# A change to a kernel

A Trainium2 kernel in raw Bass. Each change is traced through the code before it is run; then its result is given, and at the end why.

## The inputs

From the reference program:

~~~python
kernel_name = 'mk_seq_preln_d1_jaxref_r8_926a77'
_drawn_inputs = setup_inputs
def setup_inputs(seed: int=0):
    np.random.seed(seed)
    _w = jnp.asarray
    def _L0_attn_setup():
        import jax, jax.numpy as jnp
        import numpy as np
        HIDDEN = 256
        HEADS = 32
        HEAD_DIM = HIDDEN // HEADS
        MAX_POS = 64
        TABLE = 2 * MAX_POS - 1
        def _rel_bias(rel_pos, seq_len):
            pos = jnp.arange(seq_len)
            rel = pos[None, :] - pos[:, None] + (MAX_POS - 1)
            rel = jnp.clip(rel, 0, TABLE - 1)
            return rel_pos[rel].mean(axis=-1)
        key = jax.random.key(seed)
        k = jax.random.split(key, 6)
        B, S = (16, 64)
        return {'hidden_states': jax.random.normal(k[0], (B, S, HIDDEN), dtype=jnp.float32), 'wq': jax.random.normal(k[1], (HIDDEN, HIDDEN), dtype=jnp.float32) * 0.02, 'wk': jax.random.normal(k[2], (HIDDEN, HIDDEN), dtype=jnp.float32) * 0.02, 'wv': jax.random.normal(k[3], (HIDDEN, HIDDEN), dtype=jnp.float32) * 0.02, 'wo': jax.random.normal(k[4], (HIDDEN, HIDDEN), dtype=jnp.float32) * 0.02, 'rel_pos': jax.random.normal(k[5], (TABLE, HEAD_DIM), dtype=jnp.float32)}
    _L0_attn_in = _L0_attn_setup()
    def _L0_ffn_setup():
        import jax, jax.numpy as jnp
        import numpy as np
        GROUP_SIZE = 64
        def ternary_quant(w_fp32, g=GROUP_SIZE):
            w = w_fp32.astype(jnp.bfloat16)
            w_g = w.reshape(-1, g)
            scale = jnp.clip(jnp.mean(jnp.abs(w_g), axis=-1, keepdims=True), 1e-08, None)
            q = jnp.clip(jnp.round(w_g / scale), -1, 1)
            w_hat = (q * scale).reshape(w.shape)
            return w + jax.lax.stop_gradient(w_hat - w)
        def rms_norm(x):
            eps = jnp.finfo(x.dtype).eps.astype(jnp.float32)
            xf = x.astype(jnp.float32)
            inv = jax.lax.rsqrt(jnp.mean(xf * xf, axis=-1, keepdims=True) + eps)
            return (xf * inv).astype(x.dtype)
        key = jax.random.key(seed)
        k1, k2, k3 = jax.random.split(key, 3)
        B, S, D = (2, 256, 256)
        H = 4 * D
        x = jax.random.normal(k1, (B, S, D), dtype=jnp.float32).astype(jnp.bfloat16)
        w_gate_up = jax.random.normal(k2, (2 * H, D), dtype=jnp.float32) * 0.02
        w_proj = jax.random.normal(k3, (D, H), dtype=jnp.float32) * 0.02
        return {'x': x, 'w_gate_up': w_gate_up, 'w_proj': w_proj}
    _L0_ffn_in = _L0_ffn_setup()
    _d = {'L0_attn_hidden_states': _L0_attn_in['hidden_states'], 'L0_attn_wq': _L0_attn_in['wq'], 'L0_attn_wk': _L0_attn_in['wk'], 'L0_attn_wv': _L0_attn_in['wv'], 'L0_attn_wo': _L0_attn_in['wo'], 'L0_attn_rel_pos': _L0_attn_in['rel_pos'], 'L0_ffn_w_gate_up': _L0_ffn_in['w_gate_up'], 'L0_ffn_w_proj': _L0_ffn_in['w_proj']}
    _x0 = _d['L0_attn_hidden_states']
    _d['L0_attn_hidden_states'] = jax.random.normal(jax.random.fold_in(jax.random.key(seed), 1), (8, 512, 256), dtype=_x0.dtype)
    del _x0
    return _d
def setup_inputs(seed=0):
    import zlib
    import numpy as np
    out = dict(_drawn_inputs(seed))
    spreads = {}
    factors = {'L0_attn_wq': 8.0,
     'L0_attn_wk': 8.0,
     'L0_attn_wv': 8.0,
     'L0_attn_wo': 8.0,
     'L0_attn_rel_pos': 8.0}
    for name, (base, spread) in spreads.items():
        noise = np.random.default_rng([zlib.crc32(name.encode()), seed]).standard_normal(out[name].shape)
        drawn = base * np.exp(spread * noise) if base else spread * noise
        out[name] = jnp.asarray(drawn.astype(out[name].dtype))
    for name, factor in factors.items():
        out[name] = (out[name] * factor).astype(out[name].dtype)
    return out
~~~

## The kernel

This version passes the check below. Parts that the changes do not touch are left out, as marked.

~~~python
import concourse.bass as bass
from concourse import mybir
from contextlib import ExitStack
F32 = mybir.dt.float32
BF16 = mybir.dt.bfloat16
F16 = mybir.dt.float16
ALU = mybir.AluOpType
ACT = mybir.ActivationFunctionType
AX = mybir.AxisListType
P = 128
B, S, D = 8, 512, 256
H, HD = 32, 8
T = S // P
C = D // P
GH = 4
GB = H // GH
NG = B * GB
BY_DVE = GH - 1
NBUF = 4
MAX_POS = 64
TABLE = 2 * MAX_POS - 1
KB = S // 32
NEAR = 160
EXT = 1024
PARTS = 3
QK_ROWS = 6 * HD
FAR_ROWS = PARTS * KB
S_ROWS = QK_ROWS + FAR_ROWS
ALL_ROWS = S_ROWS + PARTS
VW = 2 * HD
FF = 4 * D
FT = 2 * FF // P
QG = 64
LN_EPS = 1e-5
RMS_EPS = 1.1920928955078125e-07
UP = 256.0
NT = B * T
FIRST_BANKS = (0, 1, 4, 5)
R0 = S - MAX_POS
N_GU = FT // 4
def span(eng, count, step, body):
    for u in range(step):
        body(0, u)
    with eng.Fori(1, count // step - 1) as q:
        for u in range(step):
            body(q, u)
    for u in range(step):
        body(count // step - 1, u)
def least(q, step, u, n):
    return q * step + u >= n if isinstance(q, int) else True
def below(q, step, u, n, count):
    return q * step + u + n < count if isinstance(q, int) else True
def make_link(eng, s_own):
    count = [0]
    marks = {}
    def mark(ins, what):
        count[0] += 1
        ins.then_inc(s_own, 1)
        marks[what] = count[0]
    def landed(what):
        eng.wait_ge(s_own, marks[what])
    def link(ins):
        mark(ins, "")
        landed("")
    def reset():
        eng.sem_clear(s_own)
        count[0] = 0
    return link, reset, mark, landed
def build(nc, x, wq_t, wk_t, wv_t, wo_t, rel, rel_rev, w_gu, w_p, eye, anti, hot_c, far_hi, far_lo, key_rows, out):
    with ExitStack() as ctx:
        def sb(name, shape, dt=F32):
            return ctx.enter_context(nc.sbuf_tensor(name, shape, dt))
        def scratch(name, shape, dt):
            return nc.dram_tensor(name, shape, dt).ap()
# ... lines 75 to 91 left out
        d["ps"] = ctx.enter_context(nc.psum_tensor("ps", [P, 8, S], F32))
        with ExitStack() as inner:
            d["v_all"] = inner.enter_context(nc.sbuf_tensor("v_all", [P, NG, T, GH * HD], F32))
            d["q_op"] = inner.enter_context(nc.sbuf_tensor("q_op", [P, NBUF, GH, S], BF16))
            d["k_op"] = inner.enter_context(nc.sbuf_tensor("k_op", [P, NBUF, GH, S], BF16))
            d["ops_in"] = [inner.enter_context(nc.semaphore(f"ops_in{u}")) for u in range(NBUF)]
            d["parts_out"] = [inner.enter_context(nc.semaphore(f"parts_out{a}")) for a in range(4)]
            d["rows_in"] = inner.enter_context(nc.semaphore("rows_in"))
# ... lines 100 to 103 left out
            with nc.Block() as block:
                @block.sync
                def _(sp):
                    sync(sp)
                @block.gpsimd
                def _(pool):
                    gpsimd(pool)
                @block.vector
                def _(dve):
                    vector(dve)
                @block.scalar
                def _(act):
                    scalar(act)
                @block.tensor
                def _(pe):
                    tensor(pe)
    return nc
def window(kt):
    return max(0, P * kt - 64), min(S, P * kt + P + 64)
def strip(kb):
    lo, hi = max(0, kb - 2) * 32, min(KB, kb + 3) * 32
    return lo, hi, lo - 32 * (kb - 2)
def load_operands(sp, d, g, u):
    row = 0
    for i, n in enumerate((3, 2, 1)):
        sp.dma_start(d["q_op"][row:row + HD * n, u].rearrange("r h s -> r (h s)"),
                     d["q_parts"][g, 0:n].rearrange("a (r h) s -> (a r) (h s)", h=GH)
                     ).then_inc(d["ops_in"][u], 16)
        sp.dma_start(d["k_op"][row:row + HD * n, u].rearrange("r h s -> r (h s)"),
                     d["k_parts"][g, i].rearrange("(r h) s -> r (h s)", h=GH).unsqueeze(0)
                     .broadcast_to([n, HD, GH * S])).then_inc(d["ops_in"][u], 16)
        row += HD * n
def build_projections(nc, d, x, wq_t, wk_t, wv_t, wo_t, rel, rel_rev, w_gu, w_p, eye, anti, hot_c,
                      far_hi, far_lo, key_rows):
    ps, v_all = d["ps"], d["v_all"]
    WB = 3 * D
    NQ = WB // QG
    with ExitStack() as ctx:
        def sb(name, shape, dt=F32):
            return ctx.enter_context(nc.sbuf_tensor(name, shape, dt))
        def sem(name):
            return ctx.enter_context(nc.semaphore(name))
# ... lines 146 to 155 left out
        ext_scr = nc.dram_tensor("ext_scr", [1, EXT], F32).ap()
        ext_parts_scr = nc.dram_tensor("ext_parts_scr", [PARTS, EXT], BF16).ap()
        ends_scr = nc.dram_tensor("ends_scr", [2, PARTS], F32).ap()
# ... lines 159 to 171 left out
        far_rows = sb("far_rows", [FAR_ROWS, S], BF16)
# ... lines 173 to 199 left out
        parts_ready = sem("parts_ready")
        parts_out, rows_in = d["parts_out"], d["rows_in"]
        v_done = sem("v_done")
        v_copied = sem("v_copied")
# ... lines 204 to 210 left out
        far_ready = sem("far_ready")
# ... lines 212 to 216 left out
        HALF = (EXT - P) // 4
# ... lines 218 to 226 left out
        with nc.Block() as block:
            @block.sync
            def _(sp):
                def load(q, u):
                    b = 2 * q + u
                    if least(q, 2, u, 2):
                        sp.wait_ge(xn_ready, b - 1)
                    sp.dma_start(x_sb[:, u, :, :], x[b].rearrange("(t p) d -> p t d", p=P)).then_inc(x_done[u], 16)
                def load_raw(q, u):
                    b = 2 * q + u
                    if least(q, 2, u, 2):
                        sp.wait_ge(raw_parts, 3 * (b - 1))
                    sp.dma_start(w_raw[:, u, 0:2 * D].rearrange("p (n d) -> p n d", n=2),
                                 w_gu[bass.ds(2 * P * b, 2 * P), :].rearrange("(n p) d -> p n d", p=P)
                                 ).then_inc(raw_in[u], 16)
                    sp.dma_start(w_raw[:, u, 2 * D:WB], w_p[P * u:P * u + P, bass.ds(D * q, D)]
                                 ).then_inc(raw_in[u], 16)
# ... lines 244 to 251 left out
                for dst, src in ((anti32, anti), (hot32, hot_c), (far_h, far_hi), (far_l, far_lo),
                                 (keys32, key_rows)):
                    sp.dma_start(dst[:], src).then_inc(rel_in, 16)
                load_raw(0, 1)
                def shifted_rows():
                    sp.wait_ge(ext_ready, 1)
                    sp.dma_start(ext_scr, ext[:]).then_inc(ext_out, 16)
                    sp.dma_start(ext_parts_scr.unsqueeze(0), ext_parts[:]).then_inc(ext_out, 16)
                    sp.dma_start(ends_scr.unsqueeze(0), ends[:]).then_inc(ext_out, 16)
                    sp.wait_ge(ext_out, 48)
                    sp.dma_start(toep[:], bass.AP(ext_scr.tensor, 0, [[1, P], [1, EXT - P]])).then_inc(toep_in, 16)
                    for a in range(PARTS):
                        sp.dma_start(d["near_t"][32 * a:32 * a + 32, :],
                                     bass.AP(ext_parts_scr.tensor, a * EXT + R0 - 32, [[1, 32], [1, NEAR]])
                                     ).then_inc(toep_in, 16)
                        for e in range(2):
                            sp.dma_start(end_cols[KB * a:KB * a + KB, e:e + 1],
                                         ends_scr[e:e + 1, a:a + 1].broadcast_to([KB, 1])).then_inc(toep_in, 16)
                def static_rows():
                    sp.wait_ge(far_ready, 1)
                    n = NBUF * GH
                    for op, lo, rows in ((d["q_op"], QK_ROWS, far_rows), (d["k_op"], QK_ROWS, keys)):
                        hi = lo + rows.shape[0]
                        sp.dma_start(op[lo:hi].rearrange("r u h s -> r (u h) s"),
                                     rows[:].unsqueeze(1).broadcast_to([hi - lo, n, S])).then_inc(rows_in, 16)
                def body(q, u):
                    b = 2 * q + u
                    if below(q, 2, u, 2, B):
                        load(q + 1, u)
                    if isinstance(q, int) and b >= B - 2:
                        for a in range(4):
                            sp.wait_ge(parts_out[a], 16 * PARTS)
                        load_operands(sp, d, b - (B - 2), b - (B - 2))
                    for a in range(4):
                        scr = (d["q_parts"], d["k_parts"])[a // 2]
                        g = GB * b + 4 * (a % 2)
                        sp.wait_ge(parts_ready, 4 * b + a + 1)
                        for i in range(PARTS):
                            sp.dma_start(scr[bass.ds(g, 4), i].rearrange("g r s -> g (r s)"),
                                         split[:, a, i, :]).then_inc(parts_out[a], 16)
                    if below(q, 2, u, 2, B):
                        load_raw(q + 1, u)
                    if isinstance(q, int) and b == 0:
                        shifted_rows()
                    if isinstance(q, int) and b == 1:
                        static_rows()
                span(sp, B, 2, body)
            @block.gpsimd
            def _(pool):
                link, reset, _, _ = make_link(pool, pool_own)
                nc.gpsimd.memset(consts[:, 0, :], -0.5)
                link(nc.gpsimd.memset(consts[:, 1, :], LN_EPS))
                nc.gpsimd.memset(d["bias_q"][:], 0.0).then_inc(bias_zero, 1)
                def roots(q, u):
                    pool.wait_ge(var_ready, 2 * q + u + 1)
                    link(nc.gpsimd.tensor_tensor(var_eps[:], mean_var[:, :, 1], consts[:, 1, :], ALU.add))
                    nc.gpsimd.tensor_tensor(rstd[:], var_eps[:], consts[:, 0, :], ALU.pow).then_inc(rstd_ready, 1)
                def ternary(q, u):
                    b = 2 * q + u
                    pool.wait_ge(sign_ready, b + 1)
                    if least(q, 2, u, 1):
                        pool.wait_ge(hat_ready, b)
                    link(nc.gpsimd.tensor_tensor(w_hat[:].rearrange("p (g e) -> p g e", e=QG),
                                                 w_keep[:].rearrange("p (g e) -> p g e", e=QG),
                                                 w_scale[:].unsqueeze(2).broadcast_to([P, NQ, QG]), ALU.mult))
                    link(nc.gpsimd.tensor_tensor(w_dif[:], w_hat[:], w_bf[:, u], ALU.subtract))
                    nc.gpsimd.tensor_tensor(d["w_hat_gu"][:, bass.ds(2 * b, 2), :],
                                            w_bf[:, u, 0:2 * D].rearrange("p (n d) -> p n d", n=2),
                                            w_dif[:, 0:2 * D].rearrange("p (n d) -> p n d", n=2), ALU.add)
                    nc.gpsimd.tensor_tensor(d["w_hat_p"][:, u, bass.ds(D * q, D)], w_bf[:, u, 2 * D:WB],
                                            w_dif[:, 2 * D:WB], ALU.add).then_inc(hat_ready, 1)
                roots(0, 0)
                def body(q, u):
                    reset()
                    if below(q, 2, u, 1, B):
                        roots(q + u, 1 - u)
                    ternary(q, u)
                span(pool, B, 2, body)
            @block.vector
            def _(dve):
                link, reset, mark, landed = make_link(dve, own)
                def moments(q, u):
                    b = 2 * q + u
                    if least(q, 2, u, 1):
                        dve.wait_ge(xn_ready, b)
                    dve.wait_ge(x_done[u], 16 * q + 16)
                    for t in range(T):
                        last = nc.vector.bn_stats(stats[:, t, :], x_sb[:, u, t, :])
                    link(last)
# ... lines 341 to 362 left out
                def far_bias():
                    dve.wait_ge(id_in, 16)
                    nc.vector.tensor_copy(d["id_16"][:], d["id32"][:])
                    nc.vector.tensor_copy(d["hot"][:], hot32[:])
                    nc.vector.tensor_copy(keys[:], keys32[:])
                    nc.vector.tensor_copy(d["id_bf"][:], d["id32"][:])
                    dve.wait_ge(toep_in, n_toep)
                    link(nc.vector.tensor_scalar(far_h[:], far_h[:], end_cols[:, 0:1], None, ALU.mult))
                    nc.vector.scalar_tensor_tensor(out=far_rows[:], in0=far_l[:], scalar=end_cols[:, 1:2],
                                                   in1=far_h[:], op0=ALU.mult, op1=ALU.add).then_inc(far_ready, 1)
                def g3(a):
                    return a.rearrange("p (g e) -> p g e", e=QG)
                def col(a):
                    return a.unsqueeze(2).broadcast_to([P, NQ, QG])
                def split_qk(q, u, a, step):
                    v, gain = a % 2, (HD ** -0.5, 1.0)[a // 2]
                    if step == 0:
                        dve.wait_ge(head_part, 4 * (2 * q + u) + a + 1)
                        mark(nc.vector.scalar_tensor_tensor(out=rest[:, v, :], in0=ps[:, 2 + a, :], scalar=gain,
                                                            in1=split[:, a, 0, :], op0=ALU.mult,
                                                            op1=ALU.subtract), "rest")
                    elif step == 1:
                        landed("rest")
                        mark(nc.vector.tensor_copy(split[:, a, 1, :], rest[:, v, :]), "second part")
                    else:
                        landed("second part")
                        nc.vector.tensor_tensor(split[:, a, 2, :], rest[:, v, :], split[:, a, 1, :],
                                                ALU.subtract).then_inc(parts_ready, 1)
# ... lines 391 to 405 left out
                    elif step == 3:
                        landed("edge")
                        mark(nc.vector.tensor_tensor(g3(w_big[:]), g3(w_abs[:]), col(w_edge[:]), ALU.is_gt), "big")
                    else:
                        landed("big")
                        nc.vector.tensor_tensor(w_keep[:], w_big[:], w_sgn[:], ALU.mult).then_inc(sign_ready, 1)
                moments(0, 0)
                norm(0, 0)
                bias_means()
                def body(q, u):
                    if not (isinstance(q, int) and q == 0 and u == 0):
                        reset()
                    more = below(q, 2, u, 1, B)
                    if more:
                        moments(q + u, 1 - u)
                    if least(q, 2, u, 1):
                        dve.wait_ge(parts_ready, 4 * (2 * q + u))
                    if more:
                        step_of_signs = lambda step: signs(q, u, step)
                    else:
                        step_of_signs = lambda step: None
                        for step in range(5):
                            signs(q, u, step)
                    split_qk(q, u, 0, 0)
                    step_of_signs(0)
                    split_qk(q, u, 0, 1)
                    step_of_signs(1)
                    split_qk(q, u, 0, 2)
                    if more:
                        norm(q + u, 1 - u)
                    split_qk(q, u, 1, 0)
                    step_of_signs(2)
                    split_qk(q, u, 1, 1)
                    step_of_signs(3)
                    split_qk(q, u, 1, 2)
                    dve.wait_ge(parts_ready, 4 * (2 * q + u) + 1)
                    split_qk(q, u, 2, 0)
                    step_of_signs(4)
                    split_qk(q, u, 2, 1)
                    dve.wait_ge(parts_ready, 4 * (2 * q + u) + 2)
                    split_qk(q, u, 3, 0)
                    split_qk(q, u, 2, 2)
                    split_qk(q, u, 3, 1)
                    split_qk(q, u, 3, 2)
                    if isinstance(q, int) and 2 * q + u == 1:
                        far_bias()
                span(dve, B, 2, body)
                dve.wait_ge(v_copied, T * B)
                nc.vector.memset(ps[:, 6, :], 0.0)
            @block.scalar
            def _(act):
                def copy_T(q, u):
                    b = 2 * q + u
                    for c in range(C):
                        act.wait_ge(xT_done, 2 * b + c + 1)
                        nc.scalar.copy(xnT[:, u, c, :], ps[:, c, :]).then_inc(xT_copied, 1)
                def raw(q, u):
                    b = 2 * q + u
                    act.wait_ge(raw_in[u], 32 * q + 32)
                    if least(q, 2, u, 1):
                        act.wait_ge(sign_ready, b)
                    if least(q, 2, u, 2):
                        act.wait_ge(hat_ready, b - 1)
                    nc.scalar.copy(w_bf[:, u], w_raw[:, u, :]).then_inc(raw_parts, 1)
                    nc.scalar.activation(w_abs[:], w_raw[:, u, :], ACT.Abs).then_inc(raw_parts, 1)
                    nc.scalar.activation(w_sgn[:], w_raw[:, u, :], ACT.Sign).then_inc(raw_parts, 1)
                def bias_rows(step):
                    left, middle, right = slice(0, R0), slice(R0, R0 + TABLE), slice(R0 + TABLE, EXT)
                    if step == 0:
                        act.wait_ge(beta_ready, 1)
                        nc.scalar.copy(ext[:, left], beta[:, 0, 0:1].broadcast_to([1, R0]))
                        nc.scalar.copy(ext[:, middle], beta[:, 0, :])
                        nc.scalar.copy(ext[:, right], beta[:, 0, TABLE - 1:TABLE].broadcast_to([1, EXT - R0 - TABLE]))
                    elif step == 1:
                        nc.scalar.copy(ext_parts[:, :, left], beta_parts[:, :, 0:1].broadcast_to([1, PARTS, R0]))
                    elif step == 2:
                        nc.scalar.copy(ext_parts[:, :, middle], beta_parts[:])
                        nc.scalar.copy(ext_parts[:, :, right],
                                       beta_parts[:, :, TABLE - 1:TABLE].broadcast_to([1, PARTS, EXT - R0 - TABLE]))
                    else:
                        nc.scalar.copy(ends[:, 0, :], beta_parts[:, :, 0])
                        nc.scalar.copy(ends[:, 1, :], beta_parts[:, :, TABLE - 1]).then_inc(ext_ready, 1)
                def turned_table():
                    for n in range(4):
                        act.wait_ge(flip_done, n // 2 + 1)
                        nc.scalar.copy(toepf[:, HALF * n:HALF * n + HALF],
                                       ps[:, 6 + n % 2, D:D + HALF]).then_inc(flip_copied, 1)
                def near_bias(first):
                    act.wait_ge(flip_copied, 4)
# ... lines 495 to 502 left out
                def body(q, u):
                    b = 2 * q + u
                    for a in range(4):
                        act.wait_ge(qk_done, 4 * b + a + 1)
                        if least(q, 2, u, 1):
                            act.wait_ge(parts_out[a], 16 * PARTS * b)
                        nc.scalar.activation(split[:, a, 0, :], ps[:, 2 + a, :], ACT.Copy,
                                             scale=(HD ** -0.5, 1.0)[a // 2]).then_inc(head_part, 1)
                        if isinstance(q, int) and b == 0:
                            bias_rows(a)
                        if isinstance(q, int) and b == B - 1:
                            near_bias(4 * a)
                    if below(q, 2, u, 1, B):
                        copy_T(q + u, 1 - u)
                    for t in range(T):
                        act.wait_ge(v_done, 4 * b + t + 1)
                        nc.scalar.copy(v_all[:, bass.ds(GB * b, GB), t, :],
                                       ps[:, 6 + t % 2, 0:D].rearrange("p (g c) -> p g c", g=GB)).then_inc(v_copied, 1)
                    if isinstance(q, int) and b == B - 2:
                        turned_table()
                    if below(q, 2, u, 1, B):
                        raw(q + u, 1 - u)
                span(act, B, 2, body)
            @block.tensor
            def _(pe):
# ... lines 528 to 530 left out
                def body(q, u):
                    b = 2 * q + u
                    pe.wait_ge(xT_copied, 2 * b + 2)
                    for a in range(4):
                        w = d[("wq", "wk")[a // 2]]
                        if least(q, 2, u, 1):
                            pe.wait_ge(parts_ready, 4 * b + a - 3)
                        for c in range(C):
                            last = nc.tensor.matmul(ps[:, 2 + a, :], w[:, c, P * (a % 2):P * (a % 2) + P],
                                                    xnT[:, u, c, :], start=(c == 0), stop=(c == C - 1))
                        last.then_inc(qk_done, 1)
                    if below(q, 2, u, 1, B):
                        transposes(pe, q + u, 1 - u)
                    if isinstance(q, int) and b == B - 1:
                        pe.wait_ge(flip_copied, 4)
                    for t in range(T):
                        if least(q, 2, u, 1) or t >= 2:
                            pe.wait_ge(v_copied, 4 * b + t - 1)
                        for c in range(C):
                            last = nc.tensor.matmul(ps[:, 6 + t % 2, 0:D], xnT[:, u, c, P * t:P * t + P],
                                                    d["wv"][:, c, :], start=(c == 0), stop=(c == C - 1))
                        last.then_inc(v_done, 1)
                    if isinstance(q, int) and b == B - 2:
                        pe.wait_ge(toep_in, n_toep)
                        pe.wait_ge(rel_in, 16 * 7)
                        pe.wait_ge(v_copied, 4 * b + 4)
                        for n in range(4):
                            if n == 2:
                                pe.wait_ge(flip_copied, 2)
                            last = nc.tensor.matmul(ps[:, 6 + n % 2, D:D + HALF], anti32[:],
                                                    toep[:, HALF * n:HALF * n + HALF], start=True, stop=True)
                            if n % 2:
                                last.then_inc(flip_done, 1)
                span(pe, B, 2, body)
def ahead(q, u, n):
    return q + (u + n) // NBUF, (u + n) % NBUF
def feed_forward(nc, d, x, out, ctx):
    ps, w_guT, w_pT = d["ps"], d["w_guT"], d["w_pT"]
    NF = FF // P
    def sb(name, shape, dt=F32):
        return ctx.enter_context(nc.sbuf_tensor(name, shape, dt))
    def sem(name):
        return ctx.enter_context(nc.semaphore(name))
# ... lines 574 to 624 left out
    def sync(sp):
        def load(q, u):
            if least(q, 4, u, 4):
                sp.wait_ge(y_ready, 4 * q + u - 3)
            for c in range(C):
                heads = d["ctx_scr"][bass.ds(H * q + (H // C) * c, H // C)]
                sp.dma_start(cT[:, u, c, :], heads[:, :, P * u:P * u + P]).then_inc(in_done[u], 16)
                inv = d["inv_scr"][bass.ds(H * q + (H // C) * c, H // C), P * u:P * u + P]
                sp.dma_start(inv_sums[:, u, c, :], inv.unsqueeze(1).broadcast_to([H // C, HD, P])
                             ).then_inc(in_done[u], 16)
            sp.dma_start(xr[:, u, :], x[q, P * u:P * u + P, :]).then_inc(in_done[u], 16)
        def store(q, u):
            sp.wait_ge(o_ready, 4 * q + u + 1)
            sp.dma_start(out[q, P * u:P * u + P, :], o_sb[:, u % 2, :]).then_inc(o_out[u % 2], 16)
        def first_load(u):
            load(0, u)
        def others(all_stored):
            def body(q, u):
                if below(q, 4, u, 4, NT):
                    if not isinstance(q, int):
                        all_stored()
                    load(q + 1, u)
                if least(q, 4, u, 2):
                    store(*ahead(q, u, -2))
            span(sp, NT, 4, body)
            for n in (-2, -1):
                store(NT // 4 - 1, 4 + n)
            for v in range(2):
                sp.wait_ge(o_out[v], 16 * NT // 2)
        return first_load, others
    def gpsimd(pool):
        link, reset, _, _ = make_link(pool, pool_own)
        def constant(i):
            return consts[:, i:i + 1]
        for i, value in enumerate((-0.5, LN_EPS, RMS_EPS, UP)):
            last = nc.gpsimd.memset(constant(i), value)
        link(last)
        def layer_root(q, u):
            pool.wait_ge(var_ready, 4 * q + u + 1)
            link(nc.gpsimd.tensor_tensor(var_eps[:], mean_var[:, u % 2, 1:2], constant(1), ALU.add))
            link(nc.gpsimd.tensor_tensor(root[:], var_eps[:], constant(0), ALU.pow))
            nc.gpsimd.tensor_tensor(rstd[:, u % 2:u % 2 + 1], root[:], constant(3),
                                    ALU.mult).then_inc(rstd_ready, 1)
        def rms_root(q, u):
            v = u % 2
            pool.wait_ge(sq_done, 4 * q + u + 1)
            link(nc.gpsimd.tensor_tensor(ms_eps[:], sq_sum[:, v:v + 1], constant(2), ALU.add))
            nc.gpsimd.tensor_tensor(inv[:, v:v + 1], ms_eps[:], constant(0), ALU.pow).then_inc(inv_ready, 1)
        layer_root(0, 0)
        layer_root(0, 1)
        def body(q, u):
            reset()
            if below(q, 4, u, 2, NT):
                layer_root(*ahead(q, u, 2))
            rms_root(q, u)
        span(pool, NT, 4, body)
    def vector(dve):
        link, reset, _, _ = make_link(dve, own)
        def context(q, u):
            dve.wait_ge(in_done[u], 80 * q + 80)
            nc.vector.tensor_tensor(cT[:, u], cT[:, u], inv_sums[:, u], ALU.mult).then_inc(c_ready, 1)
        def moments(q, u):
            t = 4 * q + u
            dve.wait_ge(wo_done, t + 1)
            nc.vector.tensor_tensor(y[:, u, :], wo_ps, xr[:, u, :], ALU.add).then_inc(y_ready, 1)
            dve.wait_ge(y_ready, t + 1)
            link(nc.vector.bn_stats(stats[:], y[:, u, :]))
            nc.vector.bn_aggr(mean_var[:, u % 2, :], stats[:]).then_inc(var_ready, 1)
# ... lines 693 to 704 left out
        def hidden(q, u):
            t, v = 4 * q + u, u % 2
            dve.wait_ge(silu_done, t + 1)
            dve.wait_ge(up_done, t + 1)
            nc.vector.tensor_tensor(hh[:, v, :], sil[:], ps[:, 4:6, :].rearrange("p b s -> p (b s)"),
                                    ALU.mult).then_inc(h_ready, 1)
        def low_part(q, u):
            t, v = 4 * q + u, u % 2
            dve.wait_ge(hi_ready, t + 1)
            if least(q, 4, u, 2):
                dve.wait_ge(ht_done, 2 * t - 2)
            nc.vector.scalar_tensor_tensor(out=h_lo[:, v, :], in0=hh[:, v, :], scalar=inv[:, v:v + 1],
                                           in1=h_hi[:, v, :], op0=ALU.mult,
                                           op1=ALU.subtract).then_inc(lo_ready, 1)
        def finish(q, u):
            t, v = 4 * q + u, u % 2
            dve.wait_ge(down_done, t + 1)
            if least(q, 4, u, 2):
                dve.wait_ge(o_out[v], 16 * (2 * q + u // 2))
            nc.vector.scalar_tensor_tensor(out=o_sb[:, v, :], in0=down_ps, scalar=1.0 / UP,
                                           in1=y[:, u, :], op0=ALU.mult, op1=ALU.add).then_inc(o_ready, 1)
# ... lines 726 to 736 left out
        def others(last_inverses):
            def body(q, u):
                reset()
                hidden(q, u)
                if isinstance(q, int) and 4 * q + u == 0:
                    last_inverses()
                if below(q, 4, u, 2, NT):
                    moments(*ahead(q, u, 2))
                if below(q, 4, u, 3, NT):
                    context(*ahead(q, u, 3))
                if below(q, 4, u, 2, NT):
                    norm(*ahead(q, u, 2))
                if least(q, 4, u, 1):
                    finish(*ahead(q, u, -1))
                low_part(q, u)
            span(dve, NT, 4, body)
            finish(NT // 4 - 1, 3)
        return first_norms, others
    def scalar(act):
        def copy_x(q, u):
            t = 4 * q + u
            act.wait_ge(xt_done, t + 1)
            if least(q, 4, u, 2):
                act.wait_ge(up_done, t - 1)
            nc.scalar.copy(x_T[:, u % 2], x_ps).then_inc(xt_copied, 1)
        def copy_h(q, u):
            t = 4 * q + u
            for a in range(2):
                act.wait_ge(ht_done, 2 * t + a + 1)
                if a == 0 and least(q, 4, u, 1):
                    act.wait_ge(down_done, t)
                nc.scalar.copy(h_T[:, a], h_ps[a]).then_inc(ht_copied, 1)
        def first_copy():
            copy_x(0, 0)
        def others():
            def body(q, u):
                t, v = 4 * q + u, u % 2
                act.wait_ge(gate_done, t + 1)
                if least(q, 4, u, 1):
                    act.wait_ge(h_ready, t)
                nc.scalar.activation(sil[:], ps[:, 2:4, :].rearrange("p b s -> p (b s)"), ACT.Silu,
                                     scale=1.0 / UP).then_inc(silu_done, 1)
                if below(q, 4, u, 1, NT):
                    copy_x(*ahead(q, u, 1))
                if least(q, 4, u, 1):
                    copy_h(*ahead(q, u, -1))
                act.wait_ge(h_ready, t + 1)
                nc.scalar.activation(squares[:], hh[:, v, :], ACT.Square, scale=1.0 / (UP * FF ** 0.5),
                                     accum_out=sq_sum[:, v:v + 1]).then_inc(sq_done, 1)
                act.wait_ge(inv_ready, t + 1)
                if least(q, 4, u, 2):
                    act.wait_ge(ht_done, 2 * t - 3)
                nc.scalar.activation(h_hi[:, v, :], hh[:, v, :], ACT.Identity,
                                     scale=inv[:, v:v + 1]).then_inc(hi_ready, 1)
# ... lines 791 to 793 left out
    def tensor(pe):
# ... lines 795 to 836 left out
        def down(q, u):
            t = 4 * q + u
            if least(q, 4, u, 1):
                pe.wait_ge(o_ready, t)
            if below(q, 4, u, 2, NT):
                pe.wait_ge(xt_copied, t + 3)
            for a in range(2):
# ... lines 844 to 848 left out
        def first_products(step):
            if step < 2:
                project(0, step)
            else:
                transpose_x(0, 0)
        def others(banks_free):
            def body(q, u):
                gate_up(q, u)
                if below(q, 4, u, 1, NT):
                    transpose_x(*ahead(q, u, 1))
                if isinstance(q, int) and 4 * q + u == 1:
                    banks_free()
                if least(q, 4, u, 1):
                    transpose_h(*ahead(q, u, -1))
                if below(q, 4, u, 2, NT):
                    project(*ahead(q, u, 2))
                if least(q, 4, u, 1):
                    down(*ahead(q, u, -1))
            span(pe, NT, 4, body)
            transpose_h(NT // 4 - 1, 3)
            down(NT // 4 - 1, 3)
        return first_products, others
    return sync, gpsimd, vector, scalar, tensor
def attention(nc, d, ctx, next_stage):
    ps, v_all, bias_q, hot, near_t = d["ps"], d["v_all"], d["bias_q"], d["hot"], d["near_t"]
    def sb(name, shape, dt=F32):
        return ctx.enter_context(nc.sbuf_tensor(name, shape, dt))
    def sem(name):
        return ctx.enter_context(nc.semaphore(name))
    q_op, k_op = d["q_op"], d["k_op"]
    v_st = sb("v_st", [P, 2, T, GH, VW])
    probs = sb("probs", [P, 2, GH, S])
    row_max = sb("row_max", [P, 2, GH * T])
    max_rest = sb("max_rest", [P, GH * T])
    bias_k = sb("bias_k", [P, T, 2 * P])
    max_parts = sb("max_parts", [P, 2, PARTS * GH * T], BF16)
    max_rows = sb("max_rows", [PARTS * GH * T, 2, P], BF16)
    ctx_sb = sb("ctx_sb", [P, 2, S])
    ops_in = d["ops_in"]
    s_done = [sem("s_done0"), sem("s_done1")]
    s_maxed = sem("s_maxed")
    own = sem("attn_own")
    maxp_ready = sem("maxp_ready")
    maxT_done = sem("maxT_done")
    maxr_ready = sem("maxr_ready")
    max_in = [sem("max_in0"), sem("max_in1")]
    st_done = sem("st_done")
    exp_done = sem("exp_done")
    ones_ready = sem("ones_ready")
    bias_done = sem("bias_done")
    bias_copied = sem("bias_copied")
    raw_done = sem("raw_done")
    near_added = sem("near_added")
    v_ready = sem("v_ready")
    pv_done = sem("pv_done")
    ctx_ready = sem("ctx_ready")
    ctx_out = [sem("ctx_out0"), sem("ctx_out1")]
    qk_used = sem("qk_used")
    hat_T = sem("hat_T")
    hat_copied = sem("hat_copied")
    sums_in = [sem("sums_in0"), sem("sums_in1")]
    inv_ready = sem("row_inv_ready")
    inv_out = [sem("inv_out0"), sem("inv_out1")]
    sums_sb = sb("sums_sb", [P, 2, GH * S // P])
    inv_sb = sb("inv_sb", [P, 2, GH * S // P])
    ff_sync, ff_gpsimd, ff_vector, ff_scalar, ff_tensor = next_stage
    def sync(sp):
        first_load, feed_forward_others = ff_sync(sp)
        def load(q, u):
            g = NBUF * q + u
            sp.wait_ge(qk_used, g - NBUF + 1)
            load_operands(sp, d, g, u)
        def max_in_rows(q, u):
            g = NBUF * q + u
            sp.wait_ge(maxr_ready, g + 1)
            n = GH * T
            for a in range(PARTS):
                sp.dma_start(q_op[S_ROWS + a:S_ROWS + a + 1, u].rearrange("a h (t s) -> a (h t) s", s=P),
                             max_rows[n * a:n * a + n, u % 2, :]).then_inc(max_in[u % 2], 16)
        def store(q, u):
            g = NBUF * q + u
            sp.wait_ge(ctx_ready, g + 1)
            def context_out(h):
                sp.dma_start(d["ctx_scr"][GH * g + h], ctx_sb[32 * h:32 * h + HD, u % 2, :]
                             ).then_inc(ctx_out[u % 2], 16)
            context_out(0)
            if least(q, NBUF, u, 2):
                sp.wait_ge(inv_ready, g - 1)
            for h in range(GH):
                sp.dma_start(sums_sb[32 * h:32 * h + 32, u % 2, :],
                             ctx_sb[32 * h + HD:32 * h + HD + 1, u % 2, :]).then_inc(sums_in[u % 2], 16)
            for h in range(1, GH):
                context_out(h)
        def store_inv(q, u):
            g = NBUF * q + u
            sp.wait_ge(inv_ready, g + 1)
            sp.dma_start(d["inv_scr"][bass.ds(GH * g, GH)].rearrange("h (p s) -> (h p) s", s=GH * S // P),
                         inv_sb[:, u % 2, :]).then_inc(inv_out[u % 2], 16)
        load_operands(sp, d, 2, 2)
        max_in_rows(0, 0)
        def body(q, u):
            if isinstance(q, int) and NBUF * q + u == 0:
                load_operands(sp, d, NBUF - 1, NBUF - 1)
                for a in range(4):
                    sp.wait_ge(d["parts_out"][a], 16 * PARTS * B)
            elif below(q, NBUF, u, 3, NG):
                load(*ahead(q, u, 3))
            last_maxima = isinstance(q, int) and NBUF * q + u == NG - 2
            if last_maxima:
                max_in_rows(*ahead(q, u, 1))
            if least(q, NBUF, u, 1):
                store(*ahead(q, u, -1))
            if below(q, NBUF, u, 1, NG) and not last_maxima:
                max_in_rows(*ahead(q, u, 1))
            if least(q, NBUF, u, 2):
                store_inv(*ahead(q, u, -2))
            if isinstance(q, int) and q > 0:
                for v in range(2):
                    sp.wait_ge(ctx_out[v], 16 * GH * GB // 2)
                    sp.wait_ge(inv_out[v], 16 * GB // 2)
                first_load(u)
        span(sp, NG, NBUF, body)
        store(NG // NBUF - 1, NBUF - 1)
        store_inv(NG // NBUF - 1, NBUF - 2)
        store_inv(NG // NBUF - 1, NBUF - 1)
        def all_stored():
            for v in range(2):
                sp.wait_ge(inv_out[v], 16 * NG // 2)
                sp.wait_ge(ctx_out[v], 16 * GH * NG // 2)
        feed_forward_others(all_stored)
    def gpsimd(pool):
        nc.gpsimd.memset(bias_k[:], 0.0)
        nc.gpsimd.memset(v_st[:], 1.0).then_inc(ones_ready, 1)
        pool.wait_ge(ones_ready, 1)
        def stage_values(q, u):
            g = NBUF * q + u
            if least(q, NBUF, u, 2):
                pool.wait_ge(pv_done, T * (g - 1))
            nc.gpsimd.tensor_copy(v_st[:, u % 2, :, :, 0:HD].rearrange("p t h e -> p (t h) e"),
                                  v_all[:, g, :, :].rearrange("p t (h e) -> p (t h) e", h=GH)
                                  ).then_inc(v_ready, 1)
        stage_values(0, 0)
        def body(q, u):
            if below(q, NBUF, u, 1, NG):
                stage_values(*ahead(q, u, 1))
        span(pool, NG, NBUF, body)
        ff_gpsimd(pool)
    def vector(dve):
        link, reset, _, _ = make_link(dve, own)
        def split_max(q, u, step):
            g = NBUF * q + u
            n = GH * T
            part = [max_parts[:, u % 2, n * a:n * a + n] for a in range(PARTS)]
            if step == 0:
                reset()
                dve.wait_ge(s_maxed, GH * T * (g + 1))
                if least(q, NBUF, u, 1):
                    dve.wait_ge(maxp_ready, g)
                if least(q, NBUF, u, 2):
                    dve.wait_ge(maxT_done, g - 1)
                nc.vector.tensor_scalar(part[0], row_max[:, u % 2, :], -1.0, None, ALU.mult).then_inc(own, 1)
            elif step == 1:
                dve.wait_ge(own, 1)
                nc.vector.scalar_tensor_tensor(out=max_rest[:], in0=row_max[:, u % 2, :], scalar=-1.0,
                                               in1=part[0], op0=ALU.mult, op1=ALU.subtract).then_inc(own, 1)
            elif step == 2:
                dve.wait_ge(own, 2)
                nc.vector.tensor_copy(part[1], max_rest[:]).then_inc(own, 1)
            else:
                dve.wait_ge(own, 3)
                nc.vector.tensor_tensor(part[2], max_rest[:], part[1], ALU.subtract).then_inc(maxp_ready, 1)
        def invert(q, u):
            dve.wait_ge(sums_in[u % 2], 16 * GH * (2 * q + u // 2 + 1))
            if least(q, NBUF, u, 2):
                dve.wait_ge(inv_out[u % 2], 16 * (2 * q + u // 2))
            nc.vector.reciprocal(inv_sb[:, u % 2, :], sums_sb[:, u % 2, :]).then_inc(inv_ready, 1)
        def near_bias(q, u, kt):
            lo, hi = window(kt)
            dve.wait_ge(raw_done, T * (NBUF * q + u) + kt + 1)
            near = ps[:, 2 + BY_DVE, lo:hi]
            nc.vector.tensor_tensor(near, near, bias_k[:, kt, 0:hi - lo], ALU.add).then_inc(near_added, 1)
        def maxima(q, u, first=False):
            v = u % 2
            if least(q, NBUF, u, 1):
                dve.sem_clear(s_done[1 - v])
            for i in range(GH * T):
                dve.wait_ge(s_done[v], i + 1)
                bank = FIRST_BANKS[i % 4] if first else i % 2
                last = nc.vector.tensor_tensor_reduce(out=ps[:, bank, :], in0=ps[:, bank, :],
                                                      in1=bias_q[:, i % T, :], scale=1.0, scalar=-3.0e38,
                                                      op0=ALU.add, op1=ALU.max,
                                                      accum_out=row_max[:, v, i:i + 1])
                last.then_inc(s_maxed, 1)
                if i % T == 0 and not first:
                    near_bias(*ahead(q, u, -2), i // T)
                if i in (1, 2, 3, 4) and least(q, NBUF, u, 1):
                    split_max(*ahead(q, u, -1), i - 1)
                if i == 8 and least(q, NBUF, u, 4):
                    invert(*ahead(q, u, -4))
        maxima(0, 0, first=True)
        maxima(0, 1, first=True)
        dve.wait_ge(bias_copied, 1)
        def body(q, u):
            if below(q, NBUF, u, 2, NG):
                maxima(*ahead(q, u, 2))
            else:
                if NBUF * q + u == NG - 2:
                    for step in range(4):
                        split_max(NG // NBUF - 1, NBUF - 1, step)
                if NBUF * q + u == NG - 1:
                    invert(q, 0)
                    invert(q, 1)
                    first_norms(0)
                for kt in range(T):
                    near_bias(q, u, kt)
                    if NBUF * q + u == NG - 1 and kt >= 1:
                        first_norms(kt)
        first_norms, feed_forward_others = ff_vector(dve)
        span(dve, NG, NBUF, body)
        invert(NG // NBUF - 1, 2)
        feed_forward_others(lambda: invert(NG // NBUF - 1, 3))
    def scalar(act):
        def copy_max(q, u):
            g = NBUF * q + u
            act.wait_ge(maxT_done, g + 1)
            if least(q, NBUF, u, 2):
                act.wait_ge(max_in[u % 2], 16 * PARTS * (2 * q + u // 2))
            nc.scalar.copy(max_rows[:, u % 2, :], ps[0:PARTS * GH * T, 7, 0:P]).then_inc(maxr_ready, 1)
        def copy_ctx(q, u):
            g = NBUF * q + u
            act.wait_ge(pv_done, T * (g + 1))
            if least(q, NBUF, u, 2):
                act.wait_ge(ctx_out[u % 2], 16 * GH * (2 * q + u // 2))
                act.wait_ge(sums_in[u % 2], 16 * GH * (2 * q + u // 2))
            nc.scalar.copy(ctx_sb[:, u % 2, :], ps[:, 6, :]).then_inc(ctx_ready, 1)
        act.wait_ge(ones_ready, 1)
        for kt in range(T):
            act.wait_ge(bias_done, kt // 2 + 1)
            for j in range(4):
                lo, hi, _ = strip(4 * kt + j)
                off = lo - window(kt)[0]
                last = nc.scalar.copy(bias_k[32 * j:32 * j + 32, kt, off:off + hi - lo],
                                      ps[32 * j:32 * j + 32, 2 + kt // 2,
                                         2 * P * (kt % 2) + off:2 * P * (kt % 2) + off + hi - lo])
        last.then_inc(bias_copied, 1)
        for n in range(N_GU + C):
            act.wait_ge(hat_T, n + 1)
            bank = ps[:, 2 + n % 2, :].bitcast(BF16)
            if n < N_GU:
                dst = d["w_guT"][:, :, 4 * P * n:4 * P * n + 4 * P].rearrange("p c (a i) -> p c a i", a=4)
                for c in range(C):
                    last = nc.scalar.copy(dst[:, c], bank.rearrange("p (a c i) -> p c a i", c=C, i=P)[:, c])
                last.then_inc(hat_copied, 1)
            else:
                nc.scalar.copy(d["w_pT"][:, :, P * (n - N_GU):P * (n - N_GU) + P],
                               bank.rearrange("p (j i) -> p j i", i=P)).then_inc(hat_copied, 1)
        copy_max(0, 0)
        def body(q, u):
            g = NBUF * q + u
            for kt in range(T):
                for pair in range(2):
                    act.wait_ge(st_done, 8 * g + 2 * kt + pair + 1)
                    if pair == 1:
                        act.wait_ge(near_added, T * g + kt + 1)
                    if pair == 0 and (least(q, NBUF, u, 1) or kt >= 2):
                        act.wait_ge(pv_done, T * g + kt - 1)
                    bank = 2 + 2 * pair
                    nc.scalar.activation(probs[:, kt % 2, 2 * pair:2 * pair + 2, :],
                                         ps[:, bank:bank + 2, :], ACT.Exp).then_inc(exp_done, 1)
                if kt == 0 and least(q, NBUF, u, 1):
                    copy_ctx(*ahead(q, u, -1))
                if kt == 1 and below(q, NBUF, u, 1, NG):
                    copy_max(*ahead(q, u, 1))
        span(act, NG, NBUF, body)
        first_copy, feed_forward_others = ff_scalar(act)
        first_copy()
        copy_ctx(NG // NBUF - 1, NBUF - 1)
        feed_forward_others()
    def tensor(pe):
        def weights_T(n, part):
# ... lines 1129 to 1152 left out
        def max_T(q, u):
            g = NBUF * q + u
            pe.wait_ge(maxp_ready, g + 1)
            if least(q, NBUF, u, 1):
                pe.wait_ge(maxr_ready, g)
            nc.tensor.matmul(ps[0:PARTS * GH * T, 7, 0:P], max_parts[:, u % 2, :], d["id_bf"][:],
                             start=True, stop=True).then_inc(maxT_done, 1)
        def shifted(q, u, kt, pair, between):
# ... lines 1161 to 1163 left out
            if least(q, NBUF, u, 1) or kt >= 1:
                pe.wait_ge(exp_done, 8 * g + 2 * kt + pair - 1)
            if isinstance(q, int) and g == 0 and kt == 0 and pair == 1:
                pe.wait_ge(s_maxed, 2 * GH * T)
            for h in (2 * pair + 1, 2 * pair):
# ... lines 1169 to 1185 left out
        def values(q, u, kt):
# ... lines 1187 to 1196 left out
            last.then_inc(pv_done, 1)
        pe.wait_ge(d["rows_in"], 32)
        for kt in range(T):
            for j in range(4):
# ... lines 1201 to 1217 left out
        def body(q, u):
            more = below(q, NBUF, u, 2, NG)
            for kt in range(T):
                def score(i):
                    if more:
                        scores(*ahead(q, u, 2), 4 * kt + i)
                for pair in range(2):
                    shifted(q, u, kt, pair, lambda: score(pair))
                score(2)
                if kt >= 1:
                    values(q, u, kt - 1)
                elif least(q, NBUF, u, 1):
                    values(*ahead(q, u, -1), T - 1)
                score(3)
                if kt == 1 and below(q, NBUF, u, 1, NG):
                    max_T(*ahead(q, u, 1))
                if kt >= 1 and isinstance(q, int) and NBUF * q + u == NG - 1:
                    if kt == 1:
                        pe.wait_ge(s_maxed, GH * T * NG)
                    first_products(kt - 1)
# ... lines 1238 to 1240 left out
        def banks_free():
            pe.wait_ge(ctx_ready, NG)
            pe.wait_ge(maxr_ready, NG)
        feed_forward_others(banks_free)
    return sync, gpsimd, vector, scalar, tensor
def kernel(**inputs):
# ... lines 1247 to 1251 left out
    def regroup(w):
        return np.ascontiguousarray(w.T.reshape(D, GB, GH, HD).transpose(0, 1, 3, 2).reshape(D, D))
    rel = a["L0_attn_rel_pos"]
    blk = np.arange(KB)
    row_kb = np.tile(blk, PARTS)
# ... lines 1257 to 1269 left out
    arrays["hot_c"] = np.tile(np.eye(32, dtype=f32)[::-1], (PARTS, 1))
# ... lines 1271 to 1275 left out
    aps = [nc.dram_tensor(f"in_{n}", v.shape, F32, kind="ExternalInput").ap() for n, v in arrays.items()]
    out = nc.dram_tensor("out_0", (B, S, D), F32, kind="ExternalOutput").ap()
# ... lines 1278 to 1281 left out
~~~

## The check

Each version is built for the chip and then run in the instruction-level simulator with its race detector on. The run must end, and the outputs must be finite and agree with the reference within bounds. A version can fail by a data race, a semaphore race, a deadlock, NaN or inf, wrong values, a read of memory that it has not written, or a refusal by the build. The simulator fills memory that was never written with NaN and refuses most reads of bytes that still belong to an earlier tile. The race detector takes semaphore waits and drains, with what follows from them, as order. Queue order serves between TensorE's matmuls and transposes, except in the row-tile case below; on another engine it does not order a compute instruction's write after an earlier compute instruction's read, whatever the distance. It also counts as data races, when nothing orders them, two engines on one PSUM bank and 32-partition quadrant, reads included; two matmuls from different row tiles of one tiling mode into one bank and quadrant; and two Pool instructions in which different Q7 cores both read or both write the same 16 partitions, the cores being counted from each operand's start partition. A wait on an engine's compute instruction covers its earlier compute instructions. Most reads of SBUF or PSUM bytes last written under another tensor's name are refused, padding included.

## Change 1, to the kernel above

~~~diff
--- before.py
+++ after.py
@@ -293,7 +293,7 @@
                         load_raw(q + 1, u)
                     if isinstance(q, int) and b == 0:
                         shifted_rows()
-                    if isinstance(q, int) and b == 1:
+                    if isinstance(q, int) and b == B - 2:
                         static_rows()
                 span(sp, B, 2, body)
             @block.gpsimd
@@ -447,7 +447,7 @@
                     split_qk(q, u, 2, 2)
                     split_qk(q, u, 3, 1)
                     split_qk(q, u, 3, 2)
-                    if isinstance(q, int) and 2 * q + u == 1:
+                    if isinstance(q, int) and 2 * q + u == B - 2:
                         far_bias()
                 span(dve, B, 2, body)
                 dve.wait_ge(v_copied, T * B)
~~~

### Trace

1. The diff, in order.
   - Hunk 1, sync queue: `static_rows()` moves from `b == 1` to `b == B - 2` = 6. It touches `far_ready`, `rows_in`, `far_rows`, `keys`, and rows 48 and up of `q_op` and `k_op`.
   - Hunk 2, Vector queue: `far_bias()` moves from batch 1 to batch 6. It touches `id_in`, `toep_in`, `own`, `far_ready`, `id_16`, `hot`, `keys`, `id_bf`, `far_h` and `far_rows`.

2. Is each call emitted exactly once? `span(…, B, 2, body)` gives (0,0), (0,1), a runtime loop over q = 1, 2, then (3,0), (3,1). With an integer q, b takes 0, 1, 6 and 7. Both conditions hold only at (3,0). In the loop q is not an int, so neither call is emitted there. Each runs once, as before.

3. Could the sync queue hang at b = 6? Its order is:
   - `parts_out[a]` >= 48;
   - `load_operands(sp, d, 0, 0)`;
   - `parts_ready` >= 25..28, with the split stores;
   - `sp.wait_ge(far_ready, 1)`.

   Vector reaches `far_bias()` after `split_qk(q, u, 3, 2)` of the same batch, the one that brings `parts_ready` to 28. What Vector needs before that from sync is x[7], and `load` issued it at b = 5. Scalar's `raw` for batch 7 needs `load_raw`, also issued at b = 5. No cycle forms at that wait.

4. Do waits inside `far_bias()` depend on anything later? `toep_in` is filled by `shifted_rows()` at b = 0, long before. `id_in` is not touched by the change. The tensor queue's `turned_table` inputs also wait on `toep_in`, not on `far_ready`. Scalar at b = 7 waits for `parts_out[a]` >= 48*7 = 336, met by batch 6's stores, which sync issues before `static_rows()`. That path is free.

5. Does `own` stay consistent? `far_bias()` contains one `link`, which increments and waits for its own count. At (3,0) `reset()` ran at the start, and the batch's marks precede the link in the same count. The wait covers the earlier marks. Batch 7 then starts with `reset()`, whose clear follows that completed wait. No increment is left open, because the last instruction raises `far_ready` instead.

6. Are the inputs of `far_bias()` still intact? `far_h`, `far_l`, `keys32` and `hot32` are filled once before the batches. Printed lines write only `far_h` again, inside `far_bias()` itself. `end_cols` is filled under `toep_in`. No printed wait in `far_bias()` names `rel_in`; if it sits in `bias_means`, which is left out, it still precedes the new place in Vector's order, so the move cannot lose it.

7. Does any reader want the results earlier? Of `id_16`, `id_bf` and `hot`, the only printed reader is in the attention stage (`max_T` reads `id_bf`). `transposes` is left out. `near_bias(4 * a)` on Scalar runs at b = 7 and is partly left out; its printed wait is `flip_copied`. Apart from `static_rows()`, which moves too, nothing printed in projections reads the moved results.

8. Do the late row copies clash with operand loads? `load_operands` writes rows 0..47: 24, 16 and 8. `static_rows` starts at `QK_ROWS` = 48; on the query side it covers 48..95, and `max_in_rows` writes 96..98. The rows are disjoint, so concurrent DMAs are harmless. Attention's tensor queue begins with `pe.wait_ge(d["rows_in"], 32)`, the full count of both copies. The Trainium skill's DMA page says only the full 16 per DMA proves landing; two DMAs give 32, so that read is closed.

9. Can the copies still be reading `far_rows` or `keys` when attention reuses those bytes? They are now issued near the end of projections. Tensor, and Vector and Scalar behind it through `s_done` and `bias_done`, follow the `rows_in` wait. Pool does not: `nc.gpsimd.memset(bias_k[:], 0.0)` and the `v_st` memset start at once. Whether they share bytes depends on allocations left out, and no printed address can be formed. Even at the old place no printed wait tied Pool to `rows_in`, and later `parts_out` counts do not prove these DMAs complete, since that page gives no FIFO completion. The move therefore removes no printed semaphore order, but it narrows the distance in time. This remains a residual risk.

10. Weighing: placement count, waits, the `own` clear and row ranges all close. The riskiest new access is the late copy into `q_op` and `k_op`, closed for its readers by `pe.wait_ge(d["rows_in"], 32)`. The late read of `far_rows` and `keys` against Pool's first memsets is the one possible data race, dependent on unseen layout. The forecast is a pass.

Verdict before the run: it passes the check (chance of passing: 77 in 100).

### Result

The version failed with a data race.

~~~text
RaceCondition: Single-core race (core 0)
WRITE(bias_k) without proper synchronization with prior op READ(far_rows) that updates rows_in to 16, but this WRITE only waited on rows_in >= 0. The prior op is SDMA packets on HWDGE queue of SP (qSPDynamicHW) engines 0,1,2,3,4,5,6,7,8,9,10,11,12,13,14,15 (#139 on engine 0).
Prior Instruction I-323 :  SP DMACopy wait:S[far_ready]>=1 out=[dt.bfloat16@q_op_set+393216:[[8192, 48], [512, 16], [1, 512]]] in=[dt.bfloat16@far_rows_set:[[512, 48], [0, 16], [1, 512]]] queue=qSPDynamicHW mode=Copy oob_is_err=True cce_op=AluOpType.bypass single_packet=False ant_dge_precooked=False  update:S[rows_in]+=16
Current Instruction I-2246 :  PL Memset out=[dt.float32@bias_k_set:[[1024, 128], [1, 1024]]] mode=Const constant=0 
~~~

## Why change 1 failed

Another version passed the same check. Against the failing version:

~~~diff
--- before.py
+++ after.py
@@ -912,6 +912,10 @@
     sums_sb = sb("sums_sb", [P, 2, GH * S // P])
     inv_sb = sb("inv_sb", [P, 2, GH * S // P])
     ff_sync, ff_gpsimd, ff_vector, ff_scalar, ff_tensor = next_stage
+    def projections_read(eng):
+        for a in range(4):
+            eng.wait_ge(d["parts_out"][a], 16 * PARTS * B)
+        eng.wait_ge(d["rows_in"], 32)
     def sync(sp):
         first_load, feed_forward_others = ff_sync(sp)
         def load(q, u):
@@ -945,20 +949,16 @@
             sp.dma_start(d["inv_scr"][bass.ds(GH * g, GH)].rearrange("h (p s) -> (h p) s", s=GH * S // P),
                          inv_sb[:, u % 2, :]).then_inc(inv_out[u % 2], 16)
         load_operands(sp, d, 2, 2)
+        projections_read(sp)
         max_in_rows(0, 0)
         def body(q, u):
             if isinstance(q, int) and NBUF * q + u == 0:
                 load_operands(sp, d, NBUF - 1, NBUF - 1)
-                for a in range(4):
-                    sp.wait_ge(d["parts_out"][a], 16 * PARTS * B)
             elif below(q, NBUF, u, 3, NG):
                 load(*ahead(q, u, 3))
-            last_maxima = isinstance(q, int) and NBUF * q + u == NG - 2
-            if last_maxima:
-                max_in_rows(*ahead(q, u, 1))
             if least(q, NBUF, u, 1):
                 store(*ahead(q, u, -1))
-            if below(q, NBUF, u, 1, NG) and not last_maxima:
+            if below(q, NBUF, u, 1, NG):
                 max_in_rows(*ahead(q, u, 1))
             if least(q, NBUF, u, 2):
                 store_inv(*ahead(q, u, -2))
@@ -977,6 +977,7 @@
                 sp.wait_ge(ctx_out[v], 16 * GH * NG // 2)
         feed_forward_others(all_stored)
     def gpsimd(pool):
+        projections_read(pool)
         nc.gpsimd.memset(bias_k[:], 0.0)
         nc.gpsimd.memset(v_st[:], 1.0).then_inc(ones_ready, 1)
         pool.wait_ge(ones_ready, 1)
@@ -1045,6 +1046,7 @@
                     split_max(*ahead(q, u, -1), i - 1)
                 if i == 8 and least(q, NBUF, u, 4):
                     invert(*ahead(q, u, -4))
+        projections_read(dve)
         maxima(0, 0, first=True)
         maxima(0, 1, first=True)
         dve.wait_ge(bias_copied, 1)
@@ -1081,6 +1083,7 @@
                 act.wait_ge(ctx_out[u % 2], 16 * GH * (2 * q + u // 2))
                 act.wait_ge(sums_in[u % 2], 16 * GH * (2 * q + u // 2))
             nc.scalar.copy(ctx_sb[:, u % 2, :], ps[:, 6, :]).then_inc(ctx_ready, 1)
+        projections_read(act)
         act.wait_ge(ones_ready, 1)
         for kt in range(T):
             act.wait_ge(bias_done, kt // 2 + 1)
~~~

`far_rows` lives in the `ExitStack` of `build_projections`; `bias_k` is allocated later in `attention`. The message shows their bytes overlap. The copy `op[lo:hi]` from `far_rows` raises `rows_in` to 16, but Pool's opening `nc.gpsimd.memset(bias_k[:], 0.0)` waits on nothing that covers it (`rows_in >= 0`).

At `b == 1` the same copy was covered without a `rows_in` wait. Sync issues the loads of x[7] and of its raw weights at b = 5, after that copy. Pool reaches the memset only after `var_ready` and `sign_ready` for batch 7, which rest on `x_done` and `raw_in`. By the skill page on DMA, each engine's semaphore increment lands after every earlier write from that engine, and these 128-partition loads likely use all 16. At `b == B - 2` both loads precede the copy. What sync issues after it are the copy from `keys`, operand loads and batch 7's split stores, which no printed Pool wait covers.

The repair is `eng.wait_ge(d["rows_in"], 32)` in `projections_read`, called as `projections_read(pool)` before the memset. It is a cure: 32 means both row copies have landed. A chip could be harmed too, since zeros could enter `far_rows` while the DMA still reads it and so corrupt the bias rows in `q_op`. How often was not run.

The trace in hindsight. Step 9 reached the right pair but dismissed it. It said "Even at the old place no printed wait tied Pool to `rows_in`" and that later `parts_out` counts "do not prove these DMAs complete". The first holds only for a direct wait. The second may hold for the `parts_out` stores, whose destination has an outer dimension of 4, but the step let the absence of FIFO completion per issuing queue stand for every later DMA: the page's counterexample is a later k = 1 DMA, while a later DMA on all 16 engines does cover earlier writes on each.

Following `load(q + 1, u)` and `load_raw(q + 1, u)` would have shown the last ones at b = 5: after the old copy, before the new one. Pool's chain through `var_ready` and `sign_ready` then ends before the new copy. The move removed an order; it did not merely "narrow the distance in time". Step 10 then called a pass with this open. The exact layout is unprinted, but separate scopes made reuse the thing to assume. The row ranges, the `own` count and the 336 recount correctly.

To carry over. When a DMA issue is moved later in a queue, list the later full-width DMAs whose awaited semaphores used to cover it, and see whether any remain before the next stage writes bytes of a scope that has ended. A missing direct wait at the old place does not show that the old place was unordered.
